# A change to a kernel

A Trainium2 kernel in raw Bass. Each change is traced through the code before it is run; then its result is given, and at the end why.

## The inputs

From the reference program:

~~~python
kernel_name = 'mk_lm_tower_d2_tok_ids256_r4_e4b89f'
~~~

The reference program's inputs, by name, type and shape:

~~~text
x: int32 [2, 2048]
L0_tok_token_W: float32 [128, 64]
L0_tok_pe: float32 [128, 64]
L0_attn_ln_gamma: float32 [64]
L0_attn_ln_beta: float32 [64]
L0_attn_Wq: float32 [64, 64]
L0_attn_bq: float32 [64]
L0_attn_Wk: float32 [64, 64]
L0_attn_bk: float32 [64]
L0_attn_Wv: float32 [64, 64]
L0_attn_bv: float32 [64]
L0_attn_Wpos: float32 [64, 64]
L0_attn_u_bias: float32 [4, 16]
L0_attn_v_bias: float32 [4, 16]
L0_attn_Wout: float32 [64, 64]
L0_attn_bout: float32 [64]
L0_ffn_ln1_w: float32 [64]
L0_ffn_ln2_w: float32 [64]
L0_ffn_wq: float32 [64, 64]
L0_ffn_wk: float32 [32, 64]
L0_ffn_wv: float32 [32, 64]
L0_ffn_wo: float32 [64, 64]
L0_ffn_router_w: float32 [8, 64]
L0_ffn_w1: float32 [8, 170, 64]
L0_ffn_w2: float32 [8, 64, 170]
L0_ffn_w3: float32 [8, 170, 64]
L1_attn_WQ: float32 [64, 512]
L1_attn_WK: float32 [64, 512]
L1_attn_WV: float32 [64, 512]
L1_attn_Wout: float32 [512, 64]
L1_attn_bout: float32 [64]
L1_ffn_gamma: float32 [64]
L1_ffn_beta: float32 [64]
L1_ffn_Wr: float32 [64, 8]
L1_ffn_br: float32 [8]
L1_ffn_W1: float32 [8, 64, 128]
L1_ffn_b1: float32 [8, 128]
L1_ffn_W2: float32 [8, 128, 64]
L1_ffn_b2: float32 [8, 64]
~~~

## The kernel

This version passes the check below. Parts that the changes do not touch are left out, as marked.

~~~python
import numpy as np
import concourse.bass as bass
from concourse import mybir
from contextlib import ExitStack
F32 = mybir.dt.float32
F32R = mybir.dt.float32r
I32 = mybir.dt.int32
ALU = mybir.AluOpType
ACT = mybir.ActivationFunctionType
AX = mybir.AxisListType
P = 128
B, S, D = 2, 2048, 64
N = B * S
NT = N // P
TPB = S // P
BANK = 512
# ... lines 17 to 24 left out
    def sbuf(self, name, shape, dtype=F32, ctx=None):
        return (ctx or self.whole).enter_context(self.nc.sbuf_tensor(name, shape, dtype))
    def sem(self, name):
        self.sems.append(self.nc.alloc_semaphore(name=name))
        return self.sems[-1]
# ... lines 30 to 33 left out
    def stage(self, name):
        self.stage_no += 1
        return f"{name}{self.stage_no}"
def bcast(ap, shape, axis):
    return ap.unsqueeze(axis).broadcast_to(shape)
def tiles(t, k=NT):
# ... lines 40 to 51 left out
        loaded, hot, mask_step = m.sem(tag + "_loaded"), m.sem(tag + "_hot"), m.sem(tag + "_mask")
        summed, kept = m.sem(tag + "_summed"), m.sem(tag + "_kept")
        block = c.enter_context(nc.Block())
        PER = BANK // D
        @block.sync
        def _(sp):
            sp.dma_start(ids[:], tokens.rearrange("s b -> (s b)").partition_broadcast(P)).then_inc(loaded, 16)
            sp.dma_start(table[:], token_W).then_inc(loaded, 16)
            sp.dma_start(col[:], iota).then_inc(loaded, 16)
            sp.dma_start(pe01[:], pe_rows).then_inc(loaded, 16)
# ... lines 62 to 90 left out
def normalize(m, src, dst, eps, mean=True, gamma=None, beta=None):
# ... lines 92 to 97 left out
        sums, means, var, rstd = (stat[:, k * NT:(k + 1) * NT] for k in range(4))
        step, loaded = m.sem(tag + "_step"), m.sem(tag + "_loaded")
        centred, squared, rooted = (m.sem(tag + n) for n in ("_centred", "_squared", "_rooted"))
        block = c.enter_context(nc.Block())
# ... lines 102 to 104 left out
        def _(sp):
            for k, v in loads:
                sp.dma_start(affine[:, k * D:(k + 1) * D], v.partition_broadcast(P)).then_inc(loaded, 16)
# ... lines 108 to 110 left out
        def _(act):
            for k in range(2):
                if mean:
                    act.wait_ge(centred, k + 1)
                source = dst if mean else src
                nc.scalar.activation(square[:, halves[k]], source[:, halves[k]], ACT.Square).then_inc(squared, 1)
            act.wait_ge(step, 4 if mean else 2)
            nc.scalar.activation(var, var, ACT.Sqrt, bias=eps_col[:, 0:1], scale=1.0 / D).then_inc(rooted, 1)
# ... lines 119 to 147 left out
def channels_first(m, src, dst, blocks=1, ones=0):
    nc, tag = m.nc, m.stage("turn")
    turned, copied_v, copied_s = m.sem(tag + "_turned"), m.sem(tag + "_copied_v"), m.sem(tag + "_copied_s")
    PER = BANK // P
    groups = NT // PER
    with ExitStack() as c:
        block = c.enter_context(nc.Block())
        @block.tensor
        def _(pe):
            for g in range(groups):
                if g >= 4:
                    pe.wait_ge(copied_s if g % 2 else copied_v, (g - 4) // 2 + 1)
                for j in range(PER):
                    t = g * PER + j
                    last = nc.tensor.transpose(m.bank(g % 4)[0:D, j * P:(j + 1) * P],
                                               src[:, t * D:(t + 1) * D], m.ident[:])
                last.then_inc(turned, 1)
        @block.vector
        def _(dve):
            for g in range(0, groups, 2):
                dve.wait_ge(turned, g + 1)
                nc.vector.tensor_copy(dst[0:D, g * BANK:(g + 1) * BANK], m.bank(g % 4)[0:D, :]).then_inc(copied_v, 1)
        @block.scalar
        def _(act):
            for g in range(1, groups, 2):
                act.wait_ge(turned, g + 1)
                nc.scalar.activation(dst[0:D, g * BANK:(g + 1) * BANK], m.bank(g % 4)[0:D, :],
                                     ACT.Copy).then_inc(copied_s, 1)
        if ones:
            @block.gpsimd
            def _(pool):
                nc.gpsimd.memset(dst[D:D + ones, :], 1.0)
def project_add(m, ctxT, rows, weight, dst):
    nc, tag = m.nc, m.stage("out")
    PER = BANK // D
    with ExitStack() as c:
        w = m.sbuf(tag + "_w", [rows, D], F32, c)
        loaded, made, added = m.sem(tag + "_loaded"), m.sem(tag + "_made"), m.sem(tag + "_added")
        block = c.enter_context(nc.Block())
        @block.sync
        def _(sp):
            sp.dma_start(w[:], weight).then_inc(loaded, 16)
        @block.tensor
        def _(pe):
            pe.wait_ge(loaded, 16)
            for t in range(NT):
                g, j = t // PER, t % PER
                if j == 0 and g >= 2:
                    pe.wait_ge(added, g - 1)
                last = nc.tensor.matmul(m.bank(g % 2)[:, j * D:(j + 1) * D], ctxT[0:rows, t * P:(t + 1) * P],
                                        w[:], start=True, stop=True)
                if j == PER - 1:
                    last.then_inc(made, 1)
        @block.vector
        def _(dve):
            for g in range(NT // PER):
                dve.wait_ge(made, g + 1)
                nc.vector.tensor_tensor(dst[:, g * BANK:(g + 1) * BANK], m.bank(g % 2),
                                        dst[:, g * BANK:(g + 1) * BANK], ALU.add).then_inc(added, 1)
CHUNK = BANK
CHUNKS = S // CHUNK
QT = CHUNK // P
class Item:
    def __init__(self, kind, c, x=0, y=0, at=0):
        self.kind, self.c, self.x, self.y, self.at = kind, c, x, y, at
# ... lines 213 to 222 left out
    first = sorted(pieces(0), key=lambda i: (i.y, i.x))
    items = []
# ... lines 225 to 264 left out
        if i.kind in ("rows", "join") or i.diag or i.corner:
# ... lines 266 to 272 left out
def attention(m, kind, heads, dh, prepare, spare=None):
    nc, tag = m.nc, m.stage(kind)
    causal, relative, wide = kind == "causal", kind == "relative", kind == "wide"
    W = 64 if wide else 32
    groups = P // W
    at_once = groups // 2
    items, count, uses, keys, order = head_schedule(causal, relative, at_once)
    PIECES, PAIRS = count["piece"], count["score"] // 2
    S0, X0, O_BANK, M_BANK = 0, 4, 6, 7
    ROWS_M = P if relative else 66
    row0 = P - 16 if relative else 64
    with ExitStack() as c_:
        probs = [spare[:, k * 2 * BANK:(k + 1) * 2 * BANK] if spare and k < 2 else
                 m.sbuf(f"{tag}_probs{k}", [P, 2 * BANK], F32, c_) for k in range(2 * at_once)]
        outT = [m.sbuf(f"{tag}_outT{k}", [P, CHUNK], F32, c_) for k in range(2)]
        part = [m.sbuf(f"{tag}_part{k}", [P, QT * CHUNKS], F32, c_) for k in range(2)]
        top, recip = m.sbuf(tag + "_top", [P, QT], F32, c_), m.sbuf(tag + "_recip", [P, QT], F32, c_)
        top_hi = m.sbuf(tag + "_top_hi", [P, QT], F32R, c_)
# ... lines 291 to 299 left out
        block = c_.enter_context(nc.Block())
# ... lines 301 to 303 left out
        max_cols = maxima[:].rearrange("p (t r) -> p t r", t=QT)
        CLEARED = (2 if wide else 1) + len(ops.constant_rows)
        JW = W + 2 if wide else W
# ... lines 307 to 310 left out
        def _(sp):
            ops.load_weights(sp, 0)
            sp.dma_start(values[:], ops.values_of(0)).then_inc(values_in, 16)
            with sp.Fori(1, B * heads) as it:
                sp.wait_ge(ops.weights_used, it * ops.uses)
                ops.load_weights(sp, it)
                sp.wait_ge(small_read, it * uses)
                sp.dma_start(values[:], ops.values_of(it)).then_inc(values_in, 16)
# ... lines 319 to 491 left out
    for n, (scores, mask, data) in enumerate(fixes):
        dve.memset(held[:], 0.0)
        last = n == len(fixes) - 1
# ... lines 495 to 501 left out
    row = np.arange(P)
# ... lines 503 to 505 left out
    upper = row < 64
# ... lines 507 to 510 left out
    wide = kind == "wide"
    cols = weight.shape[1]
    W, heads = (64, 8) if wide else (32, 4)
    per = BANK // cols
# ... lines 515 to 517 left out
        loaded, made, kept, cleared = (m.sem(tag + x) for x in ("_loaded", "_made", "_kept", "_cleared"))
        block = c.enter_context(nc.Block())
        @block.sync
        def _(sp):
            sp.dma_start(w[:], weight).then_inc(loaded, 16)
        @block.gpsimd
        def _(pool):
            if not wide:
                nc.gpsimd.memset(Vall[:], 0.0).then_inc(cleared, 1)
                pool.wait_ge(cleared, 1)
                nc.gpsimd.memset(Vall[:].rearrange("p (n w) -> p n w", w=W)[:, :, 16:17], 1.0).then_inc(cleared, 1)
# ... lines 529 to 560 left out
        full = m.sbuf(tag + "_pe", [P, S], F32, c)
        loaded, rounded_hi = m.sem(tag + "_loaded"), m.sem(tag + "_rounded_hi")
        block = c.enter_context(nc.Block())
        @block.sync
        def _(sp):
            sp.dma_start(full[:], pe_dup).then_inc(loaded, 16)
        @block.vector
        def _(dve):
            dve.wait_ge(loaded, 16)
            nc.vector.tensor_copy(KA[0:64, :], full[0:64, :]).then_inc(rounded_hi, 1)
            nc.vector.tensor_copy(KB[64:P, :], full[64:P, :])
            dve.wait_ge(rounded_hi, 1)
            nc.vector.tensor_tensor(KB[0:64, :], full[0:64, :], KA[0:64, :].bitcast(F32), ALU.subtract)
            nc.vector.memset(QAu[:, S:S + 2].bitcast(F32), 0.0)
            nc.vector.memset(QBu[:, S:S + 2].bitcast(F32), 0.0)
def relative_operands(XS, Vall, w_content, w_bias, w_pos, KA, KB, QAl, QBl, QAu, QBu, turn, masks, ctx_out):
    def prepare(m, tag, c):
        nc = m.nc
        COLS = 2 * P
        full, bias = (m.sbuf(tag + n, [P, COLS], F32, c) for n in ("_w", "_bias"))
        hi, lo, bias_r = (m.sbuf(tag + n, [P, COLS], F32R, c) for n in ("_w_hi", "_w_lo", "_bias_r"))
# ... lines 582 to 591 left out
        made, halved, multiplied, content, turned_q, highs, lows, shifted = (
            m.sem(tag + x) for x in ("_made", "_halved", "_multiplied", "_content", "_turned_q", "_highs", "_lows", "_shifted"))
# ... lines 594 to 596 left out
        low = slice(64, P)
# ... lines 598 to 765 left out
        def place_rows(n, small):
            rows = slice(96, P)
            for first, QA in ((n * CHUNK, QAl), (n * CHUNK + 1, QAu)):
                own = QA[rows, first:first + CHUNK]
# ... lines 770 to 783 left out
def relative_constants():
# ... lines 785 to 792 left out
    twice = lambda x: np.concatenate([x, x], 0).astype(np.float32)
    i, j = np.arange(P)[:, None], np.arange(P + 2)[None, :]
    masks = np.concatenate([j[:, :P] > i + 1, j == i + 1, i > j[:, :P] + 1, i == j - 1], 1).astype(np.int32)
    return twice(table), np.concatenate([twice(x) for x in turns], 1), masks
# ... lines 797 to 808 left out
        for first in (0, 32):
# ... lines 810 to 819 left out
class HeadWeights:
    def __init__(self, m, tag, source, cols, c):
        self.nc, self.source = m.nc, source
        self.full = m.sbuf(tag + "_w", [P, cols], F32, c)
        self.hi, self.lo = (m.sbuf(tag + n, [P, cols], F32R, c) for n in ("_w_hi", "_w_lo"))
        self.one = m.split[:, 7:8].broadcast_to([P, cols])
        self.loaded, self.ready = m.sem(tag + "_w_loaded"), m.sem(tag + "_w_ready")
# ... lines 827 to 830 left out
    def split(self, pool, it):
        pool.wait_ge(self.loaded, 32 * (it + 1))
        self.nc.gpsimd.tensor_tensor(self.hi[:], self.full[:], self.one, ALU.mult).then_inc(self.ready, 1)
        pool.wait_ge(self.ready, 2 * it + 1)
        self.nc.gpsimd.tensor_tensor(self.lo[:], self.full[:], self.hi[:].bitcast(F32), ALU.subtract).then_inc(self.ready, 1)
# ... lines 836 to 845 left out
        def _(dve):
            for out, source in pairs:
                nc.vector.tensor_copy(out, source)
def causal_operands(XS, Vall, weights, rope, ident, mask, ctx_out):
    def prepare(m, tag, c):
# ... lines 851 to 856 left out
        made, halved, multiplied, content, summed = (
            m.sem(tag + x) for x in ("_made", "_halved", "_multiplied", "_content", "_summed"))
        NC = S // BANK
        ops = Operands()
        def pe_prepare(pe, it, b, k):
# ... lines 862 to 867 left out
            last.then_inc(made, 1)
# ... lines 869 to 872 left out
        def dve_prepare(dve, it, step):
            k = step
            if k < NC:
                dve.wait_ge(made, it * NC + k + 1)
# ... lines 877 to 891 left out
        def pool_prepare(pool, it, k):
            if k == 0:
                weights_of.split(pool, it)
            if k < NC:
                pool.wait_ge(multiplied, (it * NC + k + 1) * 2)
                first, second = (products[k % 2][:, r * BANK:(r + 1) * BANK] for r in range(2))
                nc.gpsimd.tensor_tensor(first, first, second, ALU.add).then_inc(summed, 1)
        def act_prepare(act, it, k):
            if k < NC:
# ... lines 901 to 903 left out
                for out, factor in ((hi_part, 8), (x_part, 9)):
                    nc.scalar.activation(out[k % 2][:], products[k % 2][:, 0:BANK], ACT.Copy,
                                         scale=m.split[:, factor:factor + 1]).then_inc(halved, 1)
# ... lines 907 to 936 left out
JW = D + 2
GROUP = 4
class Step:
    def __init__(self, kind, g, c=0, x=0, y=0):
        self.kind, self.g, self.c, self.x, self.y = kind, g, c, x, y
        self.u = g * CHUNKS + c
        self.n = self.slots = None
def plan(heads):
    CYCLES = CHUNKS * QT // GROUP
    LEAD, PREP, TURN, JOIN = 6, -2, 4, 2
    chunks = heads * CHUNKS
    items = []
    step = lambda kind, u, x=0, y=0: Step(kind, u // CHUNKS, u % CHUNKS, x, y)
    has = lambda u: 0 <= u < chunks
    for s in range(-LEAD + PREP, chunks * CYCLES + 2 + JOIN + 1):
        u, p = divmod(s + LEAD, CYCLES)
        pieces = [step("pieces", u, p, y) for y in range(0, CHUNKS, 2)] if has(u) else []
        items += pieces[:1]
        done, k = divmod(s - 2, CYCLES)
        if has(done):
# ... lines 957 to 973 stand in the diff
        i.slots = slots
        if i.kind in ("prep", "turn", "join"):
            i.n, slots = slots, slots + 1
        if i.kind == "pieces":
            i.n, slots = slots, slots + 2
        if i.kind == "scores":
            i.n, scores = scores, scores + 2
            assert ("place", i.u) in of
        if i.kind in ("low", "place", "joined"):
            i.n = of[{"low": "prep", "place": "turn", "joined": "join"}[i.kind], i.u].n
        of[i.kind, i.u] = i
    return items, [of["turn", u].n for u in range(chunks)]
def attend(m, tag, heads, W, prepare, probs, dst):
    nc = m.nc
    groups = P // W
    items, turned = plan(heads)
    S0, X0, O_BANK = 0, SBANKS, 7
    TILES = CHUNKS * QT
    AHEAD = len(probs)
    ROWS_M = D + 1
    with ExitStack() as c_:
        outT = [m.sbuf(f"{tag}_outT{k}", [P, CHUNK], F32, c_) for k in range(2)]
# ... lines 996 to 1002 stand in the diff
        (score_ready, slot_ready, exp_done, out_ready, outT_done,
         maxima_ready, row_step, recip_step, cleared, added) = (m.sem(f"{tag}_{n}") for n in names)
        slot_free = [m.sem(f"{tag}_slot_free{k}") for k in range(SLOTS)]
        ops = prepare(m, tag, c_)
        block = c_.enter_context(nc.Block())
        max_cols = maxima[:].rearrange("p (t r) -> p t r", t=QT)
# ... lines 1009 to 1013 left out
        def _(pe):
            pe.wait_ge(cleared, 1)
            for i in items:
                if i.kind in ("prep", "turn", "join"):
                    slot_done(pe, i.n - SLOTS)
                if i.kind == "prep":
# ... lines 1020 to 1027 left out
                if i.kind == "turn":
                    pe.wait_ge(maxima_ready, i.u + 1)
# ... lines 1030 to 1062 left out
        def _(act):
            for i in items:
# ... lines 1065 to 1067 left out
                if i.kind == "scores":
                    for n in (i.n, i.n + 1):
                        act.wait_ge(score_ready, n + 1)
                        nc.scalar.activation(probs[n % AHEAD], m.bank(S0 + n % SBANKS), ACT.Exp).then_inc(exp_done, 1)
                if i.kind == "out":
                    act.wait_ge(out_ready, i.u + 1)
                    nc.scalar.activation(outT[i.u % 2][:], m.bank(O_BANK), ACT.Copy).then_inc(outT_done, 1)
        @block.vector
        def _(dve):
            nc.vector.memset(maxima[:].bitcast(F32), 0.0).then_inc(cleared, 1)
            dve.wait_ge(cleared, 1)
            for i in items:
                if i.kind == "low":
                    dve.wait_ge(ops.queries, i.u + 1)
                    ops.dve_low(i, slot(i.n)).then_inc(slot_free[i.n % SLOTS], 1)
                if i.kind == "pieces":
                    for n, y in ((i.n, i.y), (i.n + 1, i.y + 1)):
                        dve.wait_ge(slot_ready, n + 1)
                        nc.vector.tensor_reduce(part[i.c % 2][:, i.x * CHUNKS + y:i.x * CHUNKS + y + 1], slot(n),
                                                axis=AX.X, op=ALU.max).then_inc(slot_free[n % SLOTS], 1)
                if i.kind == "rows":
                    for n in range(i.slots - SLOTS, i.slots):
# ... lines 1090 to 1101 stand in the diff
                if i.kind == "joined":
                    made = slot(i.n)[:, 0:QT * JW].rearrange("p (t w) -> p t w", t=QT)
                    dve.wait_ge(slot_ready, i.n + 1)
                    if i.u >= 2:
                        dve.wait_ge(added, i.u - 1)
                    nc.vector.reciprocal(recip[i.u % 2][:], made[:, :, D]).then_inc(recip_step, 1)
                    dve.wait_ge(recip_step, i.u + 1)
                    nc.vector.tensor_tensor(scaled[i.u % 2][:].rearrange("p (t d) -> p t d", t=QT), made[:, :, 0:D],
                                            bcast(recip[i.u % 2][:], [P, QT, D], 2), ALU.mult).then_inc(slot_free[i.n % SLOTS], 1)
        @block.gpsimd
        def _(pool):
            for i in items:
                if i.kind == "joined":
                    first = (i.g // (heads // B) * TPB + i.c * QT) * D
# ... lines 1116 to 1132 stand in the diff
        def _(sp):
            for tile, name in LOADS:
                sp.dma_start(tile[:], a[name]).then_inc(loaded, 16)
            sp.dma_start(bout[:], a["wide_bout"].partition_broadcast(P)).then_inc(loaded, 16)
        @block.tensor
        def _(pe):
            pe.wait_ge(loaded, 16 * (len(LOADS) + 1))
            for k, w in enumerate((wq, wk, wv)):
                for h in range(8):
                    first = 2 * k * BANK + h * P
                    last = nc.tensor.matmul(m.psum[0:D, first:first + P], w[:, h * D:(h + 1) * D], drop[:],
                                            start=True, stop=True)
                last.then_inc(made, 1)
            pe.wait_ge(kept, 2)
            for h in range(8):
                own = slice(h * P, (h + 1) * P)
                last = nc.tensor.matmul(m.psum[:, own], turned[0][:, own], turned[1][:, own], start=True, stop=True)
            last.then_inc(made_A, 1)
            pe.wait_ge(kept, 3)
            for h in range(8):
                last = nc.tensor.matmul(m.bank(6)[:, h * D:(h + 1) * D], turned[2][:, h * P:(h + 1) * P],
                                        wo[:, h * D:(h + 1) * D], start=True, stop=True)
            last.then_inc(made_C, 1)
        @block.scalar
        def _(act):
            for k in range(3):
# ... lines 1159 to 1170 stand in the diff
            dve.wait_ge(loaded, 16 * (len(LOADS) + 1))
# ... lines 1172 to 1181 stand in the diff
        ops = Operands()
        ops.queries = m.sem(tag + "_queries")
# ... lines 1184 to 1193 stand in the diff
            return nc.vector.tensor_tensor(QL[i.g % 2][:, chunk(i)], bank, QH[i.g % 2][:, chunk(i)].bitcast(F32),
                                           ALU.subtract)
# ... lines 1196 to 1211 stand in the diff
        ops.pe_prep, ops.act_prep, ops.dve_low = pe_prep, act_prep, dve_low
        ops.pieces, ops.scores, ops.place_rows = pieces, scores, place_rows
        ops.values_of = lambda g, k: X[:, (g // 8 * TPB + k) * D:(g // 8 * TPB + k + 1) * D]
        ops.projection = lambda g: C[:, g % 8 * JW:(g % 8 + 1) * JW]
        return ops
    return prepare
def ones_first(m, X):
    with m.nc.Block() as block:
        @block.vector
        def _(dve):
            m.nc.vector.memset(tiles(X)[:, :, 0:1], 1.0)
def split_channels(m, src, FS):
    nc, tag = m.nc, m.stage("split")
    PER = BANK // P
    groups = NT // PER
    with ExitStack() as c:
        hi = [m.sbuf(f"{tag}_hi{k}", [P, BANK], F32R, c) for k in range(2)]
        x = [m.sbuf(f"{tag}_x{k}", [P, BANK], F32, c) for k in range(2)]
        twice = m.sbuf(tag + "_twice", [P, 2 * NT * D], F32, c)
        doubled_p, doubled_s, turned, halved, scaled, joined = (
            m.sem(tag + n) for n in ("_doubled_p", "_doubled_s", "_turned", "_halved", "_scaled", "_joined"))
        block = c.enter_context(nc.Block())
        def doubling(g):
            out = twice[:, g * 2 * PER * D:(g + 1) * 2 * PER * D].rearrange("p (t r d) -> p t r d", t=PER, r=2)
            one = src[:, g * PER * D:(g + 1) * PER * D].rearrange("p (t d) -> p t d", t=PER)
            return out, bcast(one, [P, PER, 2, D], 2)
        @block.gpsimd
        def _(pool):
            for g in range(0, groups, 2):
                out, one = doubling(g)
                nc.gpsimd.tensor_copy(out, one).then_inc(doubled_p, 1)
        @block.tensor
        def _(pe):
            for g in range(groups):
                pe.wait_ge(doubled_s if g % 2 else doubled_p, g // 2 + 1)
# ... lines 1247 to 1253 left out
                last.then_inc(turned, 1)
        @block.scalar
        def _(act):
            for g in range(groups):
                if g % 2 == 0:
                    out, one = doubling(g + 1)
                    nc.scalar.activation(out, one, ACT.Copy).then_inc(doubled_s, 1)
                act.wait_ge(turned, g + 1)
                if g >= 2:
                    act.wait_ge(joined, g - 1)
                nc.scalar.activation(hi[g % 2][:], m.bank(g % 2), ACT.Copy).then_inc(halved, 1)
        @block.vector
        def _(dve):
            for g in range(groups):
                dve.wait_ge(halved, g + 1)
                if g >= 2:
                    dve.wait_ge(joined, g - 1)
                nc.vector.tensor_scalar(x[g % 2][:], m.bank(g % 2), m.split[:, 4:5], None, ALU.mult).then_inc(scaled, 1)
# ... lines 1272 to 1277 stand in the diff
        full = m.sbuf(tag + "_full", [P, hi.shape[1]], F32, c)
        loaded, step = m.sem(tag + "_loaded"), m.sem(tag + "_step")
        block = c.enter_context(nc.Block())
        @block.sync
        def _(sp):
            sp.dma_start(full[0:D, :], source).then_inc(loaded, 16)
            sp.dma_start(full[D:P, :], source).then_inc(loaded, 16)
        @block.vector
        def _(dve):
            dve.wait_ge(loaded, 32)
            nc.vector.tensor_copy(hi[:], full[:]).then_inc(step, 1)
            dve.wait_ge(step, 1)
            nc.vector.tensor_tensor(lo[:], full[:], hi[:].bitcast(F32), ALU.subtract).then_inc(step, 1)
def route(m, FS, r_hi, r_lo, bias, before, gates):
    nc, tag = m.nc, m.stage("route")
    probs_first = bias is None
    with ExitStack() as c:
        logits, expo = (m.sbuf(tag + n, [P, NT * E], F32, c) for n in ("_logits", "_expo"))
        more, same = (m.sbuf(tag + n, [P, NT * E * E], F32, c) for n in ("_more", "_same"))
# ... lines 1297 to 1299 left out
        loaded, made, step, raised = (m.sem(tag + n) for n in ("_loaded", "_made", "_step", "_raised"))
        block = c.enter_context(nc.Block())
        top, total = stat[:, 0:NT], stat[:, NT:2 * NT]
# ... lines 1303 to 1306 left out
        def _(sp):
            sp.dma_start(order[:, 0:E * E], before.partition_broadcast(P)).then_inc(loaded, 16)
            if bias is not None:
                sp.dma_start(order[:, E * E:], bias.partition_broadcast(P)).then_inc(loaded, 16)
        @block.tensor
        def _(pe):
            for t in range(NT):
                out = m.bank(0)[:, t * E:(t + 1) * E]
                nc.tensor.matmul(out, FS[:, t * P:(t + 1) * P], r_hi, start=True, stop=False)
                last = nc.tensor.matmul(out, FS[:, t * P:(t + 1) * P], r_lo, start=False, stop=True)
            last.then_inc(made, 1)
        @block.scalar
        def _(act):
            act.wait_ge(step, 3)
            nc.scalar.activation(expo[:], expo[:], ACT.Exp).then_inc(raised, 1)
        @block.vector
        def _(dve):
# ... lines 1324 to 1329 left out
            dve.wait_ge(made, 1)
# ... lines 1331 to 1345 left out
            others, own = bcast(by_e(ranked), shape4, 2), bcast(by_e(ranked), shape4, 3)
# ... lines 1347 to 1362 left out
def mix_gated(m, FS, w_hi, w_lo, down, gates, dst):
    nc, tag = m.nc, m.stage("gated")
    CH = 2 * P
    with ExitStack() as c:
# ... lines 1367 to 1371 left out
        loaded, cleared, made, silu, ready, used, out_read, mix_step = (
            m.sem(tag + n) for n in "_loaded _cleared _made _silu _ready _used _out_read _mix_step".split())
        block = c.enter_context(nc.Block())
# ... lines 1375 to 1377 left out
        def _(sp):
            sp.dma_start(w_down[:, 0:E * D], down[0:P, :]).then_inc(loaded, 16)
            sp.wait_ge(cleared, 3)
            sp.dma_start(w_down[0:REST, E * D:], down[P:HID, :]).then_inc(loaded, 16)
        @block.gpsimd
        def _(pool):
            nc.gpsimd.memset(w_down[:, E * D:], 0.0).then_inc(cleared, 1)
            for tile in hidden:
                nc.gpsimd.memset(tile[:, CH:], 0.0).then_inc(cleared, 1)
        @block.tensor
        def _(pe):
            pe.wait_ge(loaded, 32)
            with pe.Fori(0, NCH // 2) as pair:
                for step in range(2 * E + 1):
                    s = step
                    if s < 2 * E:
# ... lines 1394 to 1396 left out
                        tokens = bass.ds((pair * 2 + s // E) * CH, CH)
# ... lines 1398 to 1450 left out
def mix_outputs(m, dve, n, t, bank0, gates, weighted, summed, dst, out_read, mix_step, b2=None):
# ... lines 1452 to 1467 left out
    own = dst[:, bass.ds((n * 2 + t) * D, D)]
    nc.vector.tensor_tensor(own, own, summed[:], ALU.add).then_inc(mix_step, 1)
    dve.wait_ge(mix_step, steps + STEPS)
def mix_gelu(m, FS, w_hi, w_lo, b1, down, b2, gates, dst):
    nc, tag = m.nc, m.stage("gelu")
    CH = 2 * P
    with ExitStack() as c:
# ... lines 1475 to 1480 left out
        loaded, made, raised, used, out_read, mix_step = (
            m.sem(tag + n) for n in "_loaded _made _raised _used _out_read _mix_step".split())
        block = c.enter_context(nc.Block())
        NCH = N // CH
        @block.sync
        def _(sp):
            sp.dma_start(w_down[:].rearrange("p (e d) -> p e d", e=E), down.rearrange("e h d -> h e d")).then_inc(loaded, 16)
            sp.dma_start(b1_col[:], b1).then_inc(loaded, 16)
            sp.dma_start(b2_all[:], b2.partition_broadcast(P)).then_inc(loaded, 16)
        @block.tensor
        def _(pe):
            pe.wait_ge(loaded, 48)
            with pe.Fori(0, NCH // 2) as pair:
                for step in range(2 * E + 1):
                    s = step
                    if s < 2 * E:
# ... lines 1497 to 1499 left out
                        out, tokens = m.bank(s % 2)[:, 0:CH], bass.ds((pair * 2 + s // E) * CH, CH)
# ... lines 1501 to 1515 left out
        def _(act):
            act.wait_ge(loaded, 48)
            with act.Fori(0, NCH // 2) as pair:
                for s in range(2 * E):
                    act.wait_ge(made, pair * 2 * E + s + 1)
                    if s >= 2:
                        act.wait_ge(used, pair * 2 * E + s - 1)
                    nc.scalar.activation(hidden[s % 2][:], m.bank(s % 2)[:, 0:CH], ACT.Gelu,
                                         bias=b1_col[:, s % E:s % E + 1]).then_inc(raised, 1)
# ... lines 1525 to 1539 left out
        def _(dve):
            nc.vector.tensor_tensor(dst[:, 0:half], dst[:, 0:half], src[:, 0:half], ALU.add)
        @block.gpsimd
        def _(pool):
            nc.gpsimd.tensor_tensor(dst[:, half:], dst[:, half:], src[:, half:], ALU.add)
def load(m, pairs):
    nc, loaded = m.nc, m.sem(m.stage("load"))
    with nc.Block() as block:
        @block.sync
        def _(sp):
            for sb, dram in pairs:
                sp.dma_start(sb, dram).then_inc(loaded, 16)
            sp.wait_ge(loaded, 16 * len(pairs))
def tower(nc, a, out):
    whole = ExitStack()
    with whole:
        m = Machine(nc, whole)
        m.psum = whole.enter_context(nc.psum_tensor("psum", [P, 8 * BANK], F32))
        m.bank = lambda k: m.psum[:, k * BANK:(k + 1) * BANK]
        m.H = m.sbuf("H", [P, NT * D])
        m.ident, m.split = m.sbuf("ident_sb", [P, P]), m.sbuf("split_sb", [P, 11])
        m.join = {w: m.sbuf(f"join{w}_sb", [P, w]) for w in (32, 64)}
        m.ident_r = m.sbuf("ident_r", [P, P], F32R)
        X, Y = m.sbuf("X", [P, NT * D]), m.sbuf("Y", [P, NT * D])
# ... lines 1564 to 1568 left out
        normalize(m, X, X, LN_EPS, gamma=a["ln_gamma"], beta=a["ln_beta"])
        with ExitStack() as c:
# ... lines 1571 to 1575 left out
            XS = m.sbuf("XS0", [P, N], F32R, c)
            split_channels(m, X, XS)
            with ExitStack() as c2:
                KA, KB, QAl, QBl = (m.sbuf(n, [P, S], F32R, c2) for n in ("KA", "KB", "QAl", "QBl"))
                QAu, QBu = (m.sbuf(n, [P, S + 2], F32R, c2) for n in ("QAu", "QBu"))
                turn, masks = m.sbuf("turn", [P, 4 * S], F32, c2), m.sbuf("masks", [P, 4 * P + 4], I32, c2)
# ... lines 1582 to 1590 left out
        normalize(m, X, Y, RMS_EPS, mean=False, gamma=a["ln1_w"])
        with ExitStack() as c:
            XT = m.sbuf("XT1", [D, N], F32, c)
            channels_first(m, Y, XT)
            XS = m.sbuf("XS1", [P, N], F32R, c)
# ... lines 1596 to 1602 left out
            attention(m, "causal", 4, 16, causal_operands(XS, Vall, a["causal_qk"], rope, m.ident_r, mask_r, Y))
            channels_first(m, Y, XT)
            project_add(m, XT, D, a["causal_out"], X)
        normalize(m, X, Y, RMS_EPS, mean=False, gamma=a["ln2_w"])
        add(m, m.H, X)
        with ExitStack() as c:
            FS = m.sbuf("FS0", [P, N], F32R, c)
            split_channels(m, Y, FS)
            cols = E * GATED_COLS
            w_hi, w_lo = (m.sbuf(n, [P, cols], F32R, c) for n in ("gated_hi", "gated_lo"))
            r_hi, r_lo = (m.sbuf(n, [P, E], F32R, c) for n in ("router0_hi", "router0_lo"))
            split_weights(m, a["gated_up"], w_hi, w_lo)
            split_weights(m, a["router0"], r_hi, r_lo)
            gates = m.sbuf("gates0", [P, NT * E], F32, c)
            route(m, FS, r_hi[:], r_lo[:], None, a["before"], gates)
            mix_gated(m, FS, w_hi, w_lo, a["gated_down"], gates, m.H)
# ... lines 1619 to 1632 stand in the diff
            FS = m.sbuf("FS1", [P, N], F32R, c)
            split_channels(m, X, FS)
            w_hi, w_lo = (m.sbuf(n, [P, E * P], F32R, c) for n in ("gelu_hi", "gelu_lo"))
            r_hi, r_lo = (m.sbuf(n, [P, E], F32R, c) for n in ("router1_hi", "router1_lo"))
            split_weights(m, a["gelu_up"], w_hi, w_lo)
            split_weights(m, a["router1"], r_hi, r_lo)
            gates = m.sbuf("gates1", [P, NT * E], F32, c)
            route(m, FS, r_hi[:], r_lo[:], a["router1_bias"], a["before"], gates)
            mix_gelu(m, FS, w_hi, w_lo, a["gelu_b1"], a["gelu_down"], a["gelu_b2"], gates, m.H)
        stored = m.sem("stored")
        with nc.Block() as block:
            @block.sync
            def _(sp):
                sp.dma_start(out.rearrange("b (t p) c -> p (b t) c", p=P), tiles(m.H)).then_inc(stored, 16)
                sp.wait_ge(stored, 16)
def arrays(v):
# ... lines 1649 to 1651 left out
    row = np.arange(P)
# ... lines 1653 to 1675 left out
    out = dict(
        tokens=g["x"], token_W=g["L0_tok_token_W"], pe_rows=g["L0_tok_pe"][:2].reshape(1, 2 * D), iota=iota,
        ident=eye, split=split_columns(), join32=np.tile(eye[:32, :32], (4, 1)), join64=np.tile(eye[:64, :64], (2, 1)),
# ... lines 1679 to 1686 left out
        before=(e_row[None, :] < e_row[:, None]).astype(np.float32).reshape(E * E),
# ... lines 1688 to 1707 left out
~~~

## The check

Each version is built for the chip and then run in the instruction-level simulator with its race detector on. The run must end, and the outputs must be finite and agree with the reference within bounds. A version can fail by a data race, a semaphore race, a deadlock, NaN or inf, wrong values, a read of memory that it has not written, or a refusal by the build. The simulator fills memory that was never written with NaN and refuses most reads of bytes that still belong to an earlier tile. The race detector takes semaphore waits and drains, with what follows from them, as order. Queue order serves between TensorE's matmuls and transposes, except in the row-tile case below; on another engine it does not order a compute instruction's write after an earlier compute instruction's read, whatever the distance. It also counts as data races, when nothing orders them, two engines on one PSUM bank and 32-partition quadrant, reads included; two matmuls from different row tiles of one tiling mode into one bank and quadrant; and two Pool instructions in which different Q7 cores both read or both write the same 16 partitions, the cores being counted from each operand's start partition. A wait on an engine's compute instruction covers its earlier compute instructions. Most reads of SBUF or PSUM bytes last written under another tensor's name are refused, padding included.

## Change 1, to the kernel above

~~~diff
--- before.py
+++ after.py
@@ -957,17 +957,16 @@
             items.append(step("values", done, k))
             if k == CYCLES - 1:
                 items.append(step("out", done))
+        for kind, of_chunk, k in (("prep", *divmod(s + LEAD - PREP, CYCLES)), ("turn", *divmod(s + LEAD - TURN, CYCLES)),
+                           ("join", *divmod(s - 2 - JOIN - CYCLES + 1, CYCLES))):
+            if k == 0 and has(of_chunk):
+                items += [step(kind, of_chunk), step({"prep": "low", "turn": "place", "join": "joined"}[kind], of_chunk)]
         items += pieces[1:]
         if has(u) and p == CYCLES - 1:
             items.append(step("rows", u))
         own, k = divmod(s, CYCLES)
         scores = [step("scores", own, GROUP * k + r) for r in range(0, GROUP, 2)] if has(own) else []
-        items += scores[:1]
-        for kind, u, k in (("prep", *divmod(s + LEAD - PREP, CYCLES)), ("turn", *divmod(s + LEAD - TURN, CYCLES)),
-                           ("join", *divmod(s - 2 - JOIN - CYCLES + 1, CYCLES))):
-            if k == 0 and has(u):
-                items += [step(kind, u), step({"prep": "low", "turn": "place", "join": "joined"}[kind], u)]
-        items += scores[1:]
+        items += scores
     slots = scores = 0
     of = {}
     for i in items:
@@ -996,7 +995,6 @@
         part = [m.sbuf(f"{tag}_part{k}", [P, QT * CHUNKS], F32, c_) for k in range(2)]
         top = m.sbuf(tag + "_top", [P, QT], F32, c_)
         recip = [m.sbuf(f"{tag}_recip{k}", [P, QT], F32, c_) for k in range(2)]
-        top_hi = m.sbuf(tag + "_top_hi", [P, QT], F32R, c_)
         maxima = m.sbuf(tag + "_maxima", [P, QT * ROWS_M], F32R, c_)
         scaled = [m.sbuf(f"{tag}_scaled{k}", [P, QT * D], F32, c_) for k in range(2)]
         names = "score_ready slot_ready exp_done out_ready outT_done maxima_ready row_step recip_step cleared added".split()
@@ -1090,12 +1088,8 @@
                         slot_done(dve, n)
                     nc.vector.tensor_reduce(top[:], part[i.c % 2][:].rearrange("p (t k) -> p t k", t=QT),
                                             axis=AX.X, op=ALU.max, negate=True).then_inc(row_step, 1)
-                    dve.wait_ge(row_step, i.u * 2 + 1)
-                    nc.vector.tensor_copy(top_hi[:], top[:]).then_inc(row_step, 1)
-                    dve.wait_ge(row_step, i.u * 2 + 2)
-                    nc.vector.tensor_copy(max_cols[:, :, 0], top_hi[:].bitcast(F32))
-                    nc.vector.tensor_tensor(max_cols[:, :, D], top[:], top_hi[:].bitcast(F32),
-                                            ALU.subtract).then_inc(maxima_ready, 1)
+                    dve.wait_ge(row_step, i.u + 1)
+                    nc.vector.tensor_copy(max_cols[:, :, 0:ROWS_M:D], bcast(top[:], [P, QT, 2], 2)).then_inc(maxima_ready, 1)
                 if i.kind == "place":
                     dve.wait_ge(slot_ready, i.n + 1)
                     ops.place_rows(i, slot(i.n)).then_inc(slot_free[i.n % SLOTS], 1)
@@ -1116,17 +1110,17 @@
                     own = dst[:, first:first + QT * D]
                     slot_done(pool, i.n)
                     nc.gpsimd.tensor_tensor(own, own, scaled[i.u % 2][:], ALU.add).then_inc(added, 1)
-def wide_constants(m, a, X, XS, KB, A_hi, A_lo, C):
+def wide_constants(m, a, A, C):
     nc, tag = m.nc, m.stage("wconst")
     scale = float(np.float32(1) / np.float32(np.sqrt(8)))
     ALL = 8 * P
     with ExitStack() as c:
         wq, wk, wv, wo = (m.sbuf(tag + n, [D, 8 * D], F32, c) for n in ("_wq", "_wk", "_wv", "_wo"))
         drop, pick = m.sbuf(tag + "_drop", [D, P], F32, c), m.sbuf(tag + "_pick", [P, 2], F32, c)
-        bout, A = m.sbuf(tag + "_bout", [P, D], F32, c), m.sbuf(tag + "_A", [P, ALL], F32, c)
+        bout, full = m.sbuf(tag + "_bout", [P, D], F32, c), m.sbuf(tag + "_full", [P, ALL], F32, c)
         turned = [m.sbuf(f"{tag}_turned{k}", [D, ALL], F32, c) for k in range(3)]
-        loaded, made, kept, made_A, rounded_A, made_C, cleared = (
-            m.sem(tag + n) for n in "_loaded _made _kept _made_A _rounded _made_C _cleared".split())
+        loaded, made, kept, made_A, rounded_A, made_C = (
+            m.sem(tag + n) for n in "_loaded _made _kept _made_A _rounded _made_C".split())
         block = c.enter_context(nc.Block())
         LOADS = ((wq, "wide_q"), (wk, "wide_k"), (wv, "wide_v"), (wo, "wide_out"), (drop, "drop_first"), (pick, "pick_sum"))
         @block.sync
@@ -1159,12 +1153,8 @@
                 act.wait_ge(made, k + 1)
                 nc.scalar.activation(turned[k][:], m.psum[0:D, 2 * k * BANK:2 * (k + 1) * BANK], ACT.Copy).then_inc(kept, 1)
             act.wait_ge(made_A, 1)
-            nc.scalar.activation(A_hi[:], m.psum[:, 0:2 * BANK], ACT.Copy, scale=scale).then_inc(rounded_A, 1)
             nc.scalar.activation(A[:], m.psum[:, 0:2 * BANK], ACT.Copy, scale=scale).then_inc(rounded_A, 1)
-            nc.scalar.activation(KB[D:P, :], XS[0:D, :].bitcast(F32), ACT.Copy)
-        @block.gpsimd
-        def _(pool):
-            nc.gpsimd.memset(XS[D:D + 1, :].bitcast(F32), 1.0)
+            nc.scalar.activation(full[:], m.psum[:, 0:2 * BANK], ACT.Copy, scale=scale).then_inc(rounded_A, 1)
         @block.vector
         def _(dve):
             by_head = C[:].rearrange("p (h w) -> p h w", h=8)
@@ -1172,10 +1162,10 @@
             nc.vector.tensor_tensor(tiles(m.H), tiles(m.H), bcast(bout[:], [P, NT, D], 1), ALU.add)
             nc.vector.tensor_copy(by_head[:, :, D:JW], bcast(pick[:], [P, 8, 2], 1))
             dve.wait_ge(rounded_A, 2)
-            nc.vector.tensor_tensor(A_lo[:], A[:], A_hi[:].bitcast(F32), ALU.subtract)
+            nc.vector.tensor_tensor(A[D:P, :], full[D:P, :], A[D:P, :].bitcast(F32), ALU.subtract)
             dve.wait_ge(made_C, 1)
             nc.vector.tensor_copy(by_head[:, :, 0:D], m.bank(6).rearrange("p (h d) -> p h d", h=8))
-def wide_operands(X, XS, KB, A_hi, A_lo, C):
+def wide_operands(X, XH, XL, A, C):
     def prepare(m, tag, c):
         nc = m.nc
         QH, QL = ([m.sbuf(f"{tag}{n}{k}", [P, S], F32R, c) for k in range(2)] for n in ("_QH", "_QL"))
@@ -1184,10 +1174,10 @@
         chunk = lambda i: slice(i.c * CHUNK, (i.c + 1) * CHUNK)
         upper, lower = slice(0, D), slice(D, P)
         def pe_prep(i, bank):
-            head, b = slice(i.g % 8 * P, (i.g % 8 + 1) * P), i.g // 8
-            tokens = XS[:, b * S + i.c * CHUNK:b * S + (i.c + 1) * CHUNK]
-            nc.tensor.matmul(bank, A_hi[:, head], tokens, start=True, stop=False)
-            return nc.tensor.matmul(bank, A_lo[:, head], tokens, start=False, stop=True)
+            head = A[:, i.g % 8 * P:(i.g % 8 + 1) * P]
+            tokens = slice(i.g // 8 * S + i.c * CHUNK, i.g // 8 * S + (i.c + 1) * CHUNK)
+            nc.tensor.matmul(bank, head, XH[:, tokens], start=True, stop=False)
+            return nc.tensor.matmul(bank, head, XL[:, tokens], start=False, stop=True)
         def act_prep(i, bank):
             nc.scalar.activation(QH[i.g % 2][:, chunk(i)], bank, ACT.Copy).then_inc(ops.queries, 1)
         def dve_low(i, bank):
@@ -1196,16 +1186,18 @@
         def pieces(i, bank0, bank1):
             q, first = (i.c * QT + i.x) * P, i.g // 8 * S + i.y * BANK
             Q = QH[i.g % 2][:, q:q + P]
-            return (nc.tensor.matmul(bank0, Q[upper, :], XS[upper, first:first + BANK], start=True, stop=True),
-                    nc.tensor.matmul(bank1, Q[lower, :], KB[lower, first + BANK:first + 2 * BANK], start=True, stop=True))
+            return (nc.tensor.matmul(bank0, Q[upper, :], XH[upper, first:first + BANK], start=True, stop=True),
+                    nc.tensor.matmul(bank1, Q[lower, :], XH[lower, first + BANK:first + 2 * BANK], start=True, stop=True))
         def scores(i, bank0, bank1):
             first = i.g // 8 * S + i.x * P
             k0, k1 = slice(first, first + P), slice(first + P, first + 2 * P)
             hi, lo = QH[i.g % 2][:, chunk(i)], QL[i.g % 2][:, chunk(i)]
-            nc.tensor.matmul(bank0, XS[:, k0], hi, start=True, stop=False)
-            nc.tensor.matmul(bank1, XS[:, k1], hi, start=True, stop=False)
-            return (nc.tensor.matmul(bank0, XS[upper, k0], lo[upper, :], start=False, stop=True),
-                    nc.tensor.matmul(bank1, KB[lower, k1], lo[lower, :], start=False, stop=True))
+            nc.tensor.matmul(bank0, XH[upper, k0], hi[upper, :], start=True, stop=False)
+            nc.tensor.matmul(bank1, XH[lower, k1], hi[lower, :], start=True, stop=False)
+            nc.tensor.matmul(bank0, XH[upper, k0], lo[upper, :], start=False, stop=False)
+            nc.tensor.matmul(bank1, XH[lower, k1], lo[lower, :], start=False, stop=False)
+            return (nc.tensor.matmul(bank0, XL[upper, k0], hi[upper, :], start=False, stop=True),
+                    nc.tensor.matmul(bank1, XL[lower, k1], hi[lower, :], start=False, stop=True))
         def place_rows(i, bank):
             own = QH[i.g % 2][0:D + 1, chunk(i)]
             return nc.vector.tensor_tensor(own, bank[0:D + 1, :], own.bitcast(F32), ALU.add)
@@ -1272,6 +1264,49 @@
                 dve.wait_ge(scaled, g + 1)
                 nc.vector.scalar_tensor_tensor(FS[:, g * BANK:(g + 1) * BANK], hi[g % 2][:].bitcast(F32),
                                                m.split[:, 5:6], x[g % 2][:], ALU.mult, ALU.add).then_inc(joined, 1)
+def split_twice(m, src, FH, FL):
+    nc, tag = m.nc, m.stage("split")
+    PER = BANK // P
+    groups = NT // PER
+    with ExitStack() as c:
+        twice = m.sbuf(tag + "_twice", [P, 2 * NT * D], F32, c)
+        doubled_p, doubled_s, turned, rounded_s, rest = (
+            m.sem(tag + n) for n in ("_doubled_p", "_doubled_s", "_turned", "_rounded", "_rest"))
+        block = c.enter_context(nc.Block())
+        def doubling(g):
+            out = twice[:, g * 2 * PER * D:(g + 1) * 2 * PER * D].rearrange("p (t r d) -> p t r d", t=PER, r=2)
+            one = src[:, g * PER * D:(g + 1) * PER * D].rearrange("p (t d) -> p t d", t=PER)
+            return out, bcast(one, [P, PER, 2, D], 2)
+        @block.gpsimd
+        def _(pool):
+            for g in range(0, groups, 2):
+                out, one = doubling(g)
+                nc.gpsimd.tensor_copy(out, one).then_inc(doubled_p, 1)
+        @block.tensor
+        def _(pe):
+            for g in range(groups):
+                pe.wait_ge(doubled_s if g % 2 else doubled_p, g // 2 + 1)
+                if g >= 4:
+                    pe.wait_ge(rest, g - 3)
+                for j in range(PER):
+                    t = g * PER + j
+                    last = nc.tensor.transpose(m.bank(g % 4)[:, j * P:(j + 1) * P],
+                                               twice[:, t * 2 * D:(t + 1) * 2 * D], m.ident[:])
+                last.then_inc(turned, 1)
+        @block.scalar
+        def _(act):
+            for g in range(groups):
+                if g % 2 == 0:
+                    out, one = doubling(g + 1)
+                    nc.scalar.activation(out, one, ACT.Copy).then_inc(doubled_s, 1)
+                act.wait_ge(turned, g + 1)
+                nc.scalar.activation(FH[:, g * BANK:(g + 1) * BANK], m.bank(g % 4), ACT.Copy).then_inc(rounded_s, 1)
+        @block.vector
+        def _(dve):
+            for g in range(groups):
+                own = slice(g * BANK, (g + 1) * BANK)
+                dve.wait_ge(rounded_s, g + 1)
+                nc.vector.tensor_tensor(FL[:, own], m.bank(g % 4), FH[:, own].bitcast(F32), ALU.subtract).then_inc(rest, 1)
 def split_weights(m, source, hi, lo):
     nc, tag = m.nc, m.stage("wsplit")
     with ExitStack() as c:
@@ -1619,14 +1654,14 @@
         m.renew_semaphores()
         normalize(m, m.H, X, LN_EPS)
         with ExitStack() as c:
-            XS, KB = m.sbuf("XS2", [P, N], F32R, c), m.sbuf("KB2", [P, N], F32R, c)
-            A_hi, A_lo = (m.sbuf(n, [P, 8 * P], F32R, c) for n in ("wide_A_hi", "wide_A_lo"))
+            XH, XL = (m.sbuf(n, [P, N], F32R, c) for n in ("XH", "XL"))
+            A = m.sbuf("wide_A", [P, 8 * P], F32R, c)
             C = m.sbuf("wide_C", [P, 8 * JW], F32, c)
             ones_first(m, X)
-            split_channels(m, X, XS)
-            wide_constants(m, a, X, XS, KB, A_hi, A_lo, C)
+            split_twice(m, X, XH, XL)
+            wide_constants(m, a, A, C)
             probs = [m.sbuf(f"wide_probs{k}", [P, BANK], F32, c)[:] for k in range(8)]
-            attend(m, "wide", B * 8, D, wide_operands(X, XS, KB, A_hi, A_lo, C), probs, m.H)
+            attend(m, "wide", B * 8, D, wide_operands(X, XH, XL, A, C), probs, m.H)
         normalize(m, m.H, X, LN_EPS)
         normalize(m, X, X, LN_EPS, gamma=a["gamma1"], beta=a["beta1"])
         with ExitStack() as c:
~~~

### Trace

1. Hunks in order.
 - `plan`: prep/turn/join pairs move ahead of `pieces[1:]`; the loop variable becomes `of_chunk`; both scores items become adjacent.
 - `attend`: `top_hi` goes; `row_step` counts one per chunk; one strided `tensor_copy` writes `maxima` columns 0 and 64.
 - `wide_constants`: takes only `A` and `C`; A rows 0..63 hold hi, rows 64..127 the remainder from `full`; the `KB` copy and the Pool memset go.
 - `wide_operands`: `XH`/`XL` replace `XS`/`KB`; scores become six K=64 matmuls.
 - `split_twice`: new stage; PSUM banks 0..3, five semaphores.
 - `tower`: new tensors and calls.

2. Schedule. CYCLES = 4·4/4 = 4. Prep of chunk u falls at s=4u-8, pieces at 4u-6..4u-3, rows at 4u-3, turn at 4u-2, scores at 4u..4u+3, out at 4u+5, join at 4u+7. For u=0: prep -8 (the range starts at -8), rows -3, turn -2. For u=5: prep 12, rows 17, turn 18, out 25, join 27. With 16 heads of 4 chunks, the last u=63 joins at 259, and the range stops before 64·4+5=261. Does the loop spoil `u` for the later `has(u) and p == CYCLES - 1`? It binds `of_chunk`, so `u` survives; `k` is rebound by `own, k = divmod(s, CYCLES)` before scores use it.

3. Can the new order deadlock? Each printed wait names an earlier item: turn waits for `maxima_ready` from rows one step before; low follows its prep; place follows turn; join comes two steps after out. Slot numbers follow list order, and each user waits for `i.n - SLOTS`, whose freeing item is earlier in the list: low, place and joined stand directly behind their producers, and pieces frees its own. Scores pairs do not take slots. Rows happens at s mod 4 = 1, prep at 0, turn at 2, join at 3, so no pair splits a rows step. The PE bodies are left out at 1020-1027 and 1030-1062, but the diff does not change them. No cycle appears.

4. Reuse of `probs`. Scores at step s are n=4s..4s+3, and values at s consume 4s-8..4s-5, earlier in the item order. With `AHEAD` = 8, exp 4s overwrites the buffer of 4s-8; `act.wait_ge(score_ready, n + 1)` follows a later PE matmul. Moving scores after the pairs does not disturb this.

5. Rows. The reduce increments `row_step` to u+1, and `dve.wait_ge(row_step, i.u + 1)` matches: 1, 2, ..., 64. Is `top` rewritten while the earlier copy still reads it? Before the next reduce, rows waits through `slot_done(dve, n)` for DVE pieces that come after that copy, and a wait covers earlier instructions of that engine. The Trainium skill's VectorE page says that the drain is no visibility fence; the new reduce-to-copy edge has its semaphore.

6. `max_cols[:, :, 0:ROWS_M:D]` with ROWS_M=65 and D=64 gives indices 0 and 64: shape [128,4,2]; `bcast(top[:], [P, QT, 2], 2)` gives the same shape. Output is F32R from F32, both in SBUF from partition 0. Overwriting against PE's turn(u): place(u) on DVE waited for `slot_ready` from that turn before rows(u+1) at 4u+1. Other columns stay zero from the memset, ordered by `cleared`.

7. Does dropping the low part of the maximum change values? Row 0 serves even key tiles, row 64 odd ones; both receive the same rounded `top`. A common shift cancels in `scaled = made * recip`. It stays close to the true maximum, so exp does not overflow. The two rows match provided QH rows 0 and 64 were equal before place. The passing code likely had both at zero: it had XS rows 0 and 64 equal to 1 against queries that were to contribute only the shift. `drop_first` itself is left out; its effect is inferred from that use.

8. Ones rows. `ones_first` writes `X[:,:,0]`, and `split_twice` doubles channels, so rows 0 and 64 of the transpose are 1. FH is then 1 in both and FL is 0. The removed memset of row D therefore has a substitute; `pieces` lower reads XH lower, which equals the hi copy that KB held.

9. `wide_constants`. ACT writes all of A from PSUM columns 0..1023, then `full`, each incrementing `rounded_A`; DVE waits for 2. The subtract reads `full[D:P]` and `A[D:P]`, both starting at partition 64, and overwrites A exactly in place. No other reader exists in that block. Rows 0..63 remain rounded values. `full` replaces the old F32 `A` at equal size; A_hi and A_lo shrink to one tensor, so space falls.

10. `pe_prep`: head is [128,128], tokens [128,512], both F32R. XH has identical halves, so the first matmul gives (hi+lo)·xh, the second (hi+lo)·xl. That is the full query, replicated on 128 output rows as before. One start and one stop per bank.

11. Scores. Bank0 receives upper hi·hi, upper xh·lo, upper xl·hi; bank1 the same with lower. This is the former product set: hi·xh + hi·xl + lo·xh. Each bank receives just one row tile in the group, so the row-tile rule is not met inside a pair. Could reuse by the other row tile lack order? PE bank reuse waits sit in left-out lines, but the old closing pair was already upper in bank0 and lower in bank1. The returned matmuls still stop each bank last, and the Trainium skill's TensorE page says matmuls complete in program order, so two `score_ready` increments keep their meaning. QL rows 0 and 64 are zero because low precedes place.

12. QH hazards. Pieces(u) read before place(u): place waits for the turn matmul, later on PE. Low(u) reads before place writes on the same DVE: `slot_ready` of turn follows `maxima_ready`, an increment by a DVE instruction after low. Prep of u+8 reuses the buffer at 4u+24, long after scores at 4u+3, and ACT waited for those scores.

13. `split_twice`, groups=8. Pool doubles 0,2,4,6, ACT 1,3,5,7; PE g=0 waits doubled_p≥1, g=1 doubled_s≥1, g=7 doubled_s≥4. ACT issues doubling(1) before waiting for turned 1, so no cycle. PE g=4 waits rest≥1 (group 0, same bank 0); g=7 waits rest≥4 (group 3). DVE g waits rounded_s≥g+1, so ACT has left that bank. But `rounded_s` is incremented only by Copy into FH, not by doubling, so the counts hold. DVE takes one PSUM and one SBUF input: legal. Columns 0..4095 of FH and FL are all written before any read, under their own names XH and XL. Doubled operands repeat the existing four-dimensional form.

14. Weighing. Nothing found breaks order, shape, space or value. The riskiest new access is the single strided write of `maxima`, closed by `dve.wait_ge(row_step, i.u + 1)` on one side and place's `dve.wait_ge(slot_ready, i.n + 1)` on the other. The remaining doubt is in left-out PE waits. A pass is forecast.

Verdict before the run: it passes the check (chance of passing: 85 in 100).

### Result

The version passed the check. It also gave the right result on a Trainium2 chip.

## Why change 1 passed

A near version failed with a data race:

~~~text
PsumBankConflict: PSUM bank conflict (core 0): PE WRITE(psum) and the earlier PE WRITE(psum) both use PSUM bank 0, partitions 0-31, and nothing orders them: the earlier instruction is PE instruction #7153 and engine PE is only synchronized with PE instructions through #7146. PSUM collision: two Tensor Engine matmuls from different row tiles (stationary operands at SBUF partitions 0 and 64, tiling mode 64x128) write the same PSUM bank quadrant (partitions 0-127 and 0-127) without ordering. The PE array runs different row tiles of one tiling mode concurrently; on trn2 this is NRT error 1004 (PSUM_COLLISION) at 4 or more fp32 columns per matmul and silently wrong sums at 1-2 columns.
[cut]
~~~

From that version to this one (the hunks that bear on the fault; 7 others are left out):

~~~diff
--- before.py
+++ after.py
@@ -1196,16 +1187,16 @@
             q, first = (i.c * QT + i.x) * P, i.g // 8 * S + i.y * BANK
             Q = QH[i.g % 2][:, q:q + P]
-            return (nc.tensor.matmul(bank0, Q[upper, :], XS[upper, first:first + BANK], start=True, stop=True),
-                    nc.tensor.matmul(bank1, Q[lower, :], KB[lower, first + BANK:first + 2 * BANK], start=True, stop=True))
+            return (nc.tensor.matmul(bank0, Q[upper, :], XH[upper, first:first + BANK], start=True, stop=True),
+                    nc.tensor.matmul(bank1, Q[lower, :], XH[lower, first + BANK:first + 2 * BANK], start=True, stop=True))
         def scores(i, bank0, bank1):
             first = i.g // 8 * S + i.x * P
             k0, k1 = slice(first, first + P), slice(first + P, first + 2 * P)
             hi, lo = QH[i.g % 2][:, chunk(i)], QL[i.g % 2][:, chunk(i)]
-            nc.tensor.matmul(bank0, XS[upper, k0], hi[upper, :], start=True, stop=False)
-            nc.tensor.matmul(bank1, XS[lower, k1], hi[lower, :], start=True, stop=False)
-            nc.tensor.matmul(bank0, XS[upper, k0], lo[upper, :], start=False, stop=False)
-            nc.tensor.matmul(bank1, KB[lower, k1], lo[lower, :], start=False, stop=False)
-            return (nc.tensor.matmul(bank0, XS[lower, k0], hi[lower, :], start=False, stop=True),
-                    nc.tensor.matmul(bank1, XS[upper, k1], hi[upper, :], start=False, stop=True))
+            nc.tensor.matmul(bank0, XH[upper, k0], hi[upper, :], start=True, stop=False)
+            nc.tensor.matmul(bank1, XH[lower, k1], hi[lower, :], start=True, stop=False)
+            nc.tensor.matmul(bank0, XH[upper, k0], lo[upper, :], start=False, stop=False)
+            nc.tensor.matmul(bank1, XH[lower, k1], lo[lower, :], start=False, stop=False)
+            return (nc.tensor.matmul(bank0, XL[upper, k0], hi[upper, :], start=False, stop=True),
+                    nc.tensor.matmul(bank1, XL[lower, k1], hi[lower, :], start=False, stop=True))
         def place_rows(i, bank):
             own = QH[i.g % 2][0:D + 1, chunk(i)]
@@ -1274,4 +1265,47 @@
                 nc.vector.scalar_tensor_tensor(FS[:, g * BANK:(g + 1) * BANK], hi[g % 2][:].bitcast(F32),
                                                m.split[:, 5:6], x[g % 2][:], ALU.mult, ALU.add).then_inc(joined, 1)
+def split_twice(m, src, FH, FL):
+    nc, tag = m.nc, m.stage("split")
+    PER = BANK // P
+    groups = NT // PER
+    with ExitStack() as c:
+        twice = m.sbuf(tag + "_twice", [P, 2 * NT * D], F32, c)
+        doubled_p, doubled_s, turned, rounded_s, rest = (
+            m.sem(tag + n) for n in ("_doubled_p", "_doubled_s", "_turned", "_rounded", "_rest"))
+        block = c.enter_context(nc.Block())
+        def doubling(g):
+            out = twice[:, g * 2 * PER * D:(g + 1) * 2 * PER * D].rearrange("p (t r d) -> p t r d", t=PER, r=2)
+            one = src[:, g * PER * D:(g + 1) * PER * D].rearrange("p (t d) -> p t d", t=PER)
+            return out, bcast(one, [P, PER, 2, D], 2)
+        @block.gpsimd
+        def _(pool):
+            for g in range(0, groups, 2):
+                out, one = doubling(g)
+                nc.gpsimd.tensor_copy(out, one).then_inc(doubled_p, 1)
+        @block.tensor
+        def _(pe):
+            for g in range(groups):
+                pe.wait_ge(doubled_s if g % 2 else doubled_p, g // 2 + 1)
+                if g >= 4:
+                    pe.wait_ge(rest, g - 3)
+                for j in range(PER):
+                    t = g * PER + j
+                    last = nc.tensor.transpose(m.bank(g % 4)[:, j * P:(j + 1) * P],
+                                               twice[:, t * 2 * D:(t + 1) * 2 * D], m.ident[:])
+                last.then_inc(turned, 1)
+        @block.scalar
+        def _(act):
+            for g in range(groups):
+                if g % 2 == 0:
+                    out, one = doubling(g + 1)
+                    nc.scalar.activation(out, one, ACT.Copy).then_inc(doubled_s, 1)
+                act.wait_ge(turned, g + 1)
+                nc.scalar.activation(FH[:, g * BANK:(g + 1) * BANK], m.bank(g % 4), ACT.Copy).then_inc(rounded_s, 1)
+        @block.vector
+        def _(dve):
+            for g in range(groups):
+                own = slice(g * BANK, (g + 1) * BANK)
+                dve.wait_ge(rounded_s, g + 1)
+                nc.vector.tensor_tensor(FL[:, own], m.bank(g % 4), FH[:, own].bitcast(F32), ALU.subtract).then_inc(rest, 1)
 def split_weights(m, source, hi, lo):
     nc, tag = m.nc, m.stage("wsplit")
@@ -1621,12 +1655,12 @@
         normalize(m, m.H, X, LN_EPS)
         with ExitStack() as c:
-            XS, KB = m.sbuf("XS2", [P, N], F32R, c), m.sbuf("KB2", [P, N], F32R, c)
-            A_hi, A_lo = (m.sbuf(n, [P, 8 * P], F32R, c) for n in ("wide_A_hi", "wide_A_lo"))
+            XH, XL = (m.sbuf(n, [P, N], F32R, c) for n in ("XH", "XL"))
+            A = m.sbuf("wide_A", [P, 8 * P], F32R, c)
             C = m.sbuf("wide_C", [P, 8 * JW], F32, c)
             ones_first(m, X)
-            split_channels(m, X, XS)
-            wide_constants(m, a, X, XS, KB, A_hi, A_lo, C)
+            split_twice(m, X, XH, XL)
+            wide_constants(m, a, A, C)
             probs = [m.sbuf(f"wide_probs{k}", [P, BANK], F32, c)[:] for k in range(8)]
-            attend(m, "wide", B * 8, D, wide_operands(X, XS, KB, A_hi, A_lo, C), probs, m.H)
+            attend(m, "wide", B * 8, D, wide_operands(X, XH, XL, A, C), probs, m.H)
         normalize(m, m.H, X, LN_EPS)
         normalize(m, X, X, LN_EPS, gamma=a["gamma1"], beta=a["beta1"])
~~~

The easiest place to break was `scores`, which changes from full-height matmuls plus half-height ones to six matmuls of 64 rows. The rule, stated by the message and by the Trainium skill's PSUM page, is that two row tiles of one tiling mode must not write one bank and quadrant unordered; queue order does not help there.

The near version opened `bank0` with `XS[upper, k0]` and closed it with `XS[lower, k0]`, and it did the reverse in `bank1`, with no wait between. The message gives stationary operands at partitions 0 and 64, mode 64x128, bank 0; the pair is likely `XS[lower, k0]` against an earlier `XS[upper, k0]` matmul, since `S0` is 0.

This version holds the low parts in `XL` in both halves, so the last product is `XL[upper, k0]` for `bank0` and `XL[lower, k1]` for `bank1`. Each bank of a pair thus sees one row tile. The different tiles run into different banks.

The kernel before the change opened each bank with all 128 rows, `XS[:, k0]`, and then used a single half, so it had no two row tiles of one mode in a bank within a pair.

The rest holds: `top` goes rounded into columns 0 and 64, one for each half, and the common shift cancels in the division.

The trace in hindsight. Step 11 decided it: "Each bank receives just one row tile in the group". That is the very point on which the near version failed. The final step names the strided `maxima` write as riskiest, though the row tiles in `scores` were the closer danger.

Step 11 left the reuse of a score bank by a later pair to PE waits that are left out, and step 3 left the unchanged PE bodies; the pass settles both for the simulator. Step 7 inferred zero query rows from how the passing code used them, since the contents of `drop_first` are not printed; the right values on simulator and chip support this.

To carry over. When full-height matmuls are cut into half-height ones that accumulate, list for each PSUM bank and quadrant the start partition of every stationary operand of one tiling mode: without a wait or an explicit drain, all of these must lie in the same row tile.
